# A change to a kernel

A Trainium2 kernel in Tile for eight cores. Each change is traced through the code before it is run; then its result is given, and at the end why.

## The inputs

From the reference program:

~~~python
kernel_name = 'mk_vit_tower_d1_tok_img256_94b556'
~~~

The reference program's inputs, by name, type and shape, before any split over the cores:

~~~text
x: bfloat16 [8, 3, 512, 512]
L0_tok_Wp: bfloat16 [768, 256]
L0_tok_bp: bfloat16 [256]
L0_tok_W1: bfloat16 [2, 256]
L0_tok_b1: bfloat16 [256]
L0_tok_W2: bfloat16 [256, 256]
L0_tok_b2: bfloat16 [256]
L0_attn_ln_gamma: bfloat16 [256]
L0_attn_ln_beta: bfloat16 [256]
L0_attn_W_qkv: bfloat16 [768, 256]
L0_attn_W_gate: bfloat16 [256, 256]
L0_attn_b_gate: bfloat16 [256]
L0_attn_W_final: bfloat16 [256, 256]
L0_attn_b_final: bfloat16 [256]
L0_ffn_W1: bfloat16 [256, 1024]
L0_ffn_b1: bfloat16 [1024]
L0_ffn_Wg: bfloat16 [1024, 8]
L0_ffn_bg: bfloat16 [8]
L0_ffn_Wd: bfloat16 [8, 1024, 256]
L0_ffn_bd: bfloat16 [8, 256]
~~~

## The kernel

This version passes the check below.

~~~python
import concourse.bass as bass
import concourse.tile as tile
from concourse import mybir
from concourse.masks import make_identity
from concourse.kernels.custom_comms.operand import get_peer_info
from concourse.libnrt import PhysicalAddress, logical_to_physical_core_id
AF = mybir.ActivationFunctionType
ALU = mybir.AluOpType
AX = mybir.AxisListType
ET = mybir.EngineType
BF = mybir.dt.bfloat16
F32 = mybir.dt.float32
F16 = mybir.dt.float16
I32 = mybir.dt.int32
U16 = mybir.dt.uint16
PSUM = bass.MemoryType.PSUM
EPS = 1e-5
L_LO, L_HI = 1e-20, 1e30
def phys(arm, r):
    base = arm.logical - arm.logical % 8
    return PhysicalAddress.from_phys(logical_to_physical_core_id(base + r, arm.node_id_4), node_id=arm.node_id_4)
def HTs16(t):
    return t[:].bitcast(F16).rearrange("p a (t r) -> p a t r", r=2)
def input_shard_spec():
    return {"x": (("core_a", "core_b", "hbm"), None, None, None)}
def kernel(tc, ins, outs):
    nc = tc.nc
    out = outs[0]
    const = tc.alloc_tile_pool(name="const", bufs=1)
    V, S, G, PE = nc.vector, nc.scalar, nc.gpsimd, nc.tensor
    S.preload_act_table_set("natural_log_exp_and_others")
    mid = tc.alloc_tile_pool(name="mid", bufs=1)
    xpool = tc.alloc_tile_pool(name="xpool", bufs=1)
    wps = xpool.tile([128, 8, 256], BF, name="wps")
    wsrc = ins["L0_tok_Wp"].rearrange("(c py m s) d -> s (c py) m d", c=3, py=16, m=8, s=2)
    xs = xpool.tile([128, 32, 512], BF, name="xs")
    xin = ins["x"]
    on16 = const.tile([128, 128], F16, name="on16")
    V.memset(on16[:], 1.0)
    wz = xpool.tile([128, 512], F16, name="wz")
    V.memset(wz[:], 0.0)
    V.memset(wps[96:128].rearrange("p a b -> p (a b)").bitcast(F32), 0.0)
    xsz = xs[96:128].rearrange("p a b -> p (a b)").bitcast(F32)
    V.memset(xsz[:, 0:2048], 0.0)
    V.memset(xsz[:, 2048:4096], 0.0)
    def load_x(ch, s, eng):
        for c in range(3):
            p0 = s * 48 + c * 16
            src = xin[0, c].rearrange("(i py) w -> py i w", py=16)[:, ch * 8:(ch + 1) * 8, s:512]
            eng.dma_start(out=xs[p0:p0 + 16, ch * 8:(ch + 1) * 8, 0:512 - s], in_=src)
    vrow1 = const.tile([6, 128], BF, name="vrow1")
    vrows = const.tile([14, 128], BF, name="vrows")
    r = 0
    cols = {}
    for nm, src, n in [("w1", ins["L0_tok_W1"], 4), ("b1", ins["L0_tok_b1"], 2),
                       ("gam", ins["L0_attn_ln_gamma"], 2), ("bet", ins["L0_attn_ln_beta"], 2),
                       ("bg", ins["L0_attn_b_gate"], 2), ("fb1", ins["L0_ffn_b1"], 8)]:
        src = src.rearrange("k (c p) -> (k c) p", p=128) if len(src.shape) > 1 else src.rearrange("(c p) -> c p", p=128)
        if nm in ("w1", "b1"):
            nc.scalar.dma_start(out=vrow1[r:r + n, :], in_=src)
        else:
            G.dma_start(out=vrows[r - 6:r - 6 + n, :], in_=src)
        cols[nm] = r
        r += n
    nc.sync.dma_start(out=wps[0:48], in_=wsrc[0])
    nc.scalar.dma_start(out=wps[48:96], in_=wsrc[1])
    load_x(0, 0, nc.sync)
    load_x(0, 1, nc.scalar)
    w2 = xpool.tile([128, 2, 256], BF, name="w2")
    nc.sync.dma_start(out=w2[:], in_=ins["L0_tok_W2"].rearrange("(a p) c -> p a c", p=128))
    load_x(1, 0, nc.sync)
    load_x(1, 1, nc.sync)
    wqkv = xpool.tile([128, 8, 256], BF, name="wqkv")
    nc.sync.dma_start(out=wqkv[:, 0:6, :], in_=ins["L0_attn_W_qkv"].rearrange("(a p) c -> p a c", p=128))
    nc.sync.dma_start(out=wqkv[:, 6:8, :], in_=ins["L0_attn_W_gate"].rearrange("(a p) c -> p a c", p=128))
    for ch in range(2, 4):
        load_x(ch, 0, nc.sync)
        load_x(ch, 1, nc.sync)
    ident = const.tile([128, 128], BF, name="ident")
    make_identity(nc, ident[:])
    gidx = const.tile([128, 32], F32, name="gidx")
    G.iota(gidx[:], pattern=[[1, 32]], base=0, channel_multiplier=0, allow_small_or_imprecise_dtypes=True)
    rows = const.tile([2, 256], BF, name="rows")
    G.dma_start(out=rows[0:1, :], in_=ins["L0_tok_bp"].rearrange("(o d) -> o d", o=1))
    G.dma_start(out=rows[1:2, :], in_=ins["L0_tok_b2"].rearrange("(o d) -> o d", o=1))
    G.memset(xsz[:, 4096:8192], 0.0)
    bfin = const.tile([1, 256], BF, name="bfin")
    wfn = const.tile([128, 2, 256], BF, name="wfn")
    ffw1 = const.tile([128, 2, 1024], BF, name="ffw1")
    ffwg = const.tile([128, 8, 8], BF, name="ffwg")
    ffbg = const.tile([1, 8], BF, name="ffbg")
    ffbd = const.tile([8, 256], BF, name="ffbd")
    ffwd = const.tile([128, 8, 8, 256], BF, name="ffwd")
    def load_late():
        nc.sync.dma_start(out=wfn[:], in_=ins["L0_attn_W_final"].rearrange("(a p) c -> p a c", p=128))
        nc.sync.dma_start(out=bfin[:], in_=ins["L0_attn_b_final"].rearrange("(o d) -> o d", o=1))
        nc.sync.dma_start(out=ffw1[:], in_=ins["L0_ffn_W1"].rearrange("(a p) c -> p a c", p=128))
        nc.sync.dma_start(out=ffwg[:], in_=ins["L0_ffn_Wg"].rearrange("(a p) c -> p a c", p=128))
        nc.sync.dma_start(out=ffbg[:], in_=ins["L0_ffn_bg"].rearrange("(o d) -> o d", o=1))
        nc.sync.dma_start(out=ffbd[:], in_=ins["L0_ffn_bd"][:, :])
        wdsrc = ins["L0_ffn_Wd"].rearrange("e (k p) d -> p e k d", p=128)
        for k in range(4):
            nc.sync.dma_start(out=ffwd[:, 2 * k:2 * k + 2], in_=wdsrc[:, 2 * k:2 * k + 2])
    id16 = const.tile([128, 128], F16, name="id16")
    V.tensor_copy(id16[:], ident[:])
    ones = const.tile([2, 128], BF, name="ones")
    V.memset(ones[:], 1.0)
    onec = const.tile([128, 1], F32, name="onec")
    V.memset(onec[:], 1.0)
    eps1 = const.tile([128, 2], F32, name="eps1")
    V.memset(eps1[:, 0:1], EPS)
    V.memset(eps1[:, 1:2], EPS * EPS)
    hh = const.tile([128, 8, 256], F32, name="hh")
    n1s = const.tile([128, 8, 256], F16, name="n1s")
    R = const.tile([128, 8, 256], F32, name="R")
    qT = const.tile([128, 2, 1024], F16, name="qT")
    qz = mid.tile([128, 4, 2, 1024], F16, name="qz")
    kT = const.tile([128, 2, 1024], F16, name="kT")
    gT = const.tile([128, 2, 1024], F16, name="gT")
    vv = const.tile([128, 8, 256], F16, name="vv")
    aT = const.tile([128, 2, 1024], F16, name="aT")
    wfT = const.tile([128, 2, 256], BF, name="wfT")
    pv = const.tile([128, 20], F32, name="pv")
    hbg = const.tile([128, 2], F32, name="hbg")
    Lall = const.tile([128, 2, 8, 4], F32, name="Lall")
    nrm = mid.tile([128, 2, 1024], F16, name="nrm")
    n1T = mid.tile([128, 2, 1024], F16, name="n1T")
    wT = mid.tile([128, 2, 1024], BF, name="wT")
    hid = xpool.tile([128, 2, 1024], F16, name="hid")
    psO = tc.alloc_tile_pool(name="psO", bufs=1, space=PSUM)
    man = tc.manual_schedule(engines={ET.PE, ET.Activation})
    man.__enter__()
    accQ = psO.tile([128, 1024], F32, name="acc")
    qslot = [0]
    def qbank():
        qslot[0] ^= 1
        return accQ[:, qslot[0] * 512:qslot[0] * 512 + 512]
    def do_k(ch, gs, eng, pq=None):
        pq = qbank() if pq is None else pq
        cs = slice(ch * 256, ch * 256 + 256)
        for g in gs:
            for c in range(2):
                PE.matmul(pq[:, g * 256:(g + 1) * 256], lhsT=wT[:, c, 256 + g * 128:384 + g * 128], rhs=nrm[:, c, cs],
                          start=(c == 0), stop=(c == 1))
        src = pq[:, gs[0] * 256:(gs[-1] + 1) * 256].rearrange("p (g t) -> p g t", t=256)
        (S.copy if eng is S else V.tensor_copy)(kT[:, gs[0]:gs[-1] + 1, cs], src)
    def do_q(ch, eng):
        pq = qbank()
        cs = slice(ch * 256, ch * 256 + 256)
        for g in range(2):
            for c in range(2):
                PE.matmul(pq[:, g * 256:(g + 1) * 256], lhsT=wT[:, c, g * 128:128 + g * 128], rhs=nrm[:, c, cs],
                          start=(c == 0), stop=(c == 1))
        src = pq.rearrange("p (g t) -> p g t", t=256)
        if eng is S:
            S.mul(qT[:, :, cs], src, 32 ** -0.5)
        else:
            V.tensor_scalar(out=qT[:, :, cs], in0=src, scalar1=32 ** -0.5, scalar2=None, op0=ALU.mult)
    def pad_q(ch, eng):
        cs = slice(ch * 256, ch * 256 + 256)
        for h in range(4):
            hp = slice(32 * h, 32 * h + 32)
            eng.tensor_copy(qz[hp, h, :, cs], qT[hp, :, cs])
    def do_v(ch, eng):
        pq = qbank()
        for u in range(2):
            T = 2 * ch + u
            for c in range(2):
                PE.matmul(pq[:, u * 256:(u + 1) * 256], lhsT=nrm[:, c, T * 128:(T + 1) * 128], rhs=wT[:, c, 512:768],
                          start=(c == 0), stop=(c == 1))
        (S.copy if eng is S else V.tensor_copy)(vv[:, 2 * ch:2 * ch + 2, :], pq.rearrange("p (u d) -> p u d", u=2))
    def do_n1t(half):
        pq = qbank().bitcast(F16)
        for t4 in range(4):
            for c in range(2):
                PE.transpose(pq[:, c * 512 + t4 * 128:c * 512 + (t4 + 1) * 128], n1s[:, half * 4 + t4, c * 128:(c + 1) * 128], id16[:])
        V.tensor_copy(n1T[:, :, half * 512:half * 512 + 512], pq.rearrange("p (c t) -> p c t", c=2))
    def do_gate(half, g):
        pq = qbank()
        hs = slice(half * 512, half * 512 + 512)
        for c in range(2):
            PE.matmul(pq, lhsT=wT[:, c, 768 + g * 128:768 + (g + 1) * 128], rhs=n1T[:, c, hs], start=(c == 0), stop=(c == 1))
        S.activation(out=gT[:, g, hs], in_=pq, func=AF.Tanh, scale=0.5, bias=hbg[:, g:g + 1])
    def do_wf():
        pq = qbank().bitcast(BF)
        for c in range(2):
            for a in range(2):
                PE.transpose(pq[:, c * 256 + a * 128:c * 256 + (a + 1) * 128], wfn[:, a, c * 128:(c + 1) * 128], ident[:])
        V.tensor_scalar(out=wfT[:].rearrange("p a b -> p (a b)"), in0=pq[:, 0:512], scalar1=0.5, scalar2=None, op0=ALU.mult)
    with tc.tile_pool(name="psT", bufs=2, space=PSUM) as psT, \
         tc.tile_pool(name="psE", bufs=4, space=PSUM) as psE, \
         tc.tile_pool(name="wk", bufs=3) as wk:
        def warm(n, w=512):
            for _ in range(n):
                PE.matmul(qbank()[:, 0:w], lhsT=on16[:], rhs=wz[:, 0:w], start=True, stop=True)
        wzf = wz[:].bitcast(F32)
        for h in range(4):
            S.activation(out=qz[:, h].rearrange("p g t -> p (g t)").bitcast(F32).rearrange("p (a b) -> p a b", b=256),
                         in_=wzf.unsqueeze(1).to_broadcast([128, 4, 256]), func=AF.Copy)
        warm(7)
        pt = psT.tile([128, 1024], BF, name="pt")
        PE.transpose(pt[:, 0:6], vrow1[:, :], ident[0:6, 0:6])
        V.tensor_copy(pv[:, 0:6], pt[:, 0:6])
        V.tensor_scalar(out=gidx[:], in0=gidx[:], scalar1=1.0 / 31.0, scalar2=None, op0=ALU.mult)
        for c in range(2):
            pa = wk.tile([128, 32], F32, name="pa")
            pb = wk.tile([128, 32], F32, name="pb")
            V.tensor_scalar(out=pa[:], in0=gidx[:], scalar1=pv[:, cols["w1"] + c:cols["w1"] + c + 1],
                            scalar2=pv[:, cols["b1"] + c:cols["b1"] + c + 1], op0=ALU.mult, op1=ALU.add)
            V.tensor_scalar(out=pb[:], in0=gidx[:], scalar1=pv[:, cols["w1"] + 2 + c:cols["w1"] + 3 + c],
                            scalar2=None, op0=ALU.mult)
            tmp = wk.tile([128, 32, 32], F32, name="postmp")
            V.tensor_tensor(out=tmp[:], in0=pa[:].unsqueeze(2).to_broadcast([128, 32, 32]),
                            in1=pb[:].unsqueeze(1).to_broadcast([128, 32, 32]), op=ALU.add)
            V.tensor_scalar(out=hid[:, c, :], in0=tmp[:].rearrange("p a b -> p (a b)"), scalar1=0.0, scalar2=None, op0=ALU.max)
        pes, mvs, rss = {}, {}, {}
        def patch(ch):
            pes[ch] = psE.tile([128, 2, 256], F32, name="pe")
            for u in range(2):
                T = 2 * ch + u
                for m in range(8):
                    lhsT = xs[:, T * 4:(T + 1) * 4, :].rearrange("p i (j x) -> p (i j) x", x=16)[:, :, 2 * m]
                    PE.matmul(pes[ch][:, u, :], lhsT=lhsT, rhs=wps[:, m, :], start=(u == 0 and m == 0), stop=False)
        def pos(ch):
            for u in range(2):
                T = 2 * ch + u
                for c in range(2):
                    PE.matmul(pes[ch][:, u, :], lhsT=hid[:, c, T * 128:(T + 1) * 128], rhs=w2[:, c, :], start=False, stop=False)
                PE.matmul(pes[ch][:, u, :], lhsT=ones[0:2, 0:128], rhs=rows[0:2, :], start=False, stop=(u == 1))
        def norms(ch, fill=None):
            mv = wk.tile([128, 2, 2], F32, name="mv")
            for u in range(2):
                T = 2 * ch + u
                st = wk.tile([128, 6], F32, name="st")
                V.bn_stats(st[:], pes[ch][:, u, :])
                V.bn_aggr(mv[:, u, :], st[:])
            S.copy(hh[:, 2 * ch:2 * ch + 2, :], pes[ch][:])
            if fill:
                fill()
            ln = wk.tile([128, 2, 2], F32, name="ln")
            S.activation(out=ln[:, 1, :], in_=mv[:, :, 1], func=AF.Ln, scale=1.0 + EPS, bias=eps1[:, 1:2])
            S.activation(out=ln[:, 0, :], in_=mv[:, :, 1], func=AF.Ln, scale=1.0, bias=eps1[:, 0:1])
            rs = wk.tile([128, 2, 2], F32, name="rs")
            S.activation(out=rs[:], in_=ln[:], func=AF.Exp, scale=-0.5)
            mvs[ch], rss[ch] = mv, rs
            for u in range(2):
                T = 2 * ch + u
                G.tensor_scalar(out=n1s[:, T, :], in0=hh[:, T, :], scalar1=mv[:, u, 0:1], scalar2=rs[:, 0, u:u + 1], op0=ALU.subtract, op1=ALU.mult)
        def trans(ch):
            ptn = psT.tile([128, 1024], F16, name="pt")
            for u in range(2):
                T = 2 * ch + u
                n12 = wk.tile([128, 256], F16, name="n12")
                V.tensor_scalar(out=n12[:], in0=hh[:, T, :], scalar1=mvs[ch][:, u, 0:1], scalar2=rss[ch][:, 1, u:u + 1], op0=ALU.subtract, op1=ALU.mult)
                for c in range(2):
                    PE.transpose(ptn[:, c * 256 + u * 128:c * 256 + (u + 1) * 128], n12[:, c * 128:(c + 1) * 128], id16[:])
            for c in range(2):
                V.tensor_scalar(out=nrm[:, c, ch * 256:(ch + 1) * 256], in0=ptn[:, c * 256:(c + 1) * 256],
                                scalar1=pv[:, cols["gam"] + c:cols["gam"] + c + 1],
                                scalar2=pv[:, cols["bet"] + c:cols["bet"] + c + 1], op0=ALU.mult, op1=ALU.add)
        warm(6)
        patch(0)
        pt = psT.tile([128, 1024], BF, name="pt")
        PE.transpose(pt[:, 32:46], vrows[:, :], ident[0:14, 0:14])
        V.tensor_copy(pv[:, 6:20], pt[:, 32:46])
        V.tensor_scalar(out=hbg[:], in0=pv[:, cols["bg"]:cols["bg"] + 2], scalar1=0.5, scalar2=None, op0=ALU.mult)
        patch(1)
        pos(0)
        norms(0)
        pos(1)
        norms(1)
        patch(2)
        pos(2)
        norms(2)
        trans(0)
        patch(3)
        pos(3)
        pw = []
        for c in range(2):
            pw.append(psT.tile([128, 1024], BF, name="pt"))
            for a in range(8):
                PE.transpose(pw[c][:, a * 128:(a + 1) * 128], wqkv[:, a, c * 128:(c + 1) * 128], ident[:])
        norms(3, lambda: S.copy(wT[:, 0, 0:512], pw[0][:, 0:512]))
        S.copy(wT[:, 1, 0:512], pw[1][:, 0:512])
        for c in range(2):
            V.tensor_copy(wT[:, c, 512:1024], pw[c][:, 512:1024])
        warm(2)
        trans(1)
        pk = lambda: psE.tile([128, 2, 256], F32, name="pe")[:].rearrange("p a b -> p (a b)")
        do_k(0, (0, 1), S, pk())
        do_q(0, S)
        warm(2)
        trans(2)
        do_k(1, (0, 1), S, pk())
        warm(2)
        do_k(2, (0, 1), S, pk())
        S.preload_act_table_set("exp_and_others")
        warm(2)
        trans(3)
        do_k(3, (0,), S, pk())
        pad_q(0, V)
        warm(2)
    xpool.release()
    load_late()
    kw = dict(allow_small_or_imprecise_dtypes=True)
    w8 = const.tile([128, 8], F32, name="w8")
    G.iota(w8[:], pattern=[[-1, 8]], base=8, channel_multiplier=0, **kw)
    m128 = const.tile([128, 8], F32, name="m128")
    G.iota(m128[:], pattern=[[128, 8]], base=0, channel_multiplier=0, **kw)
    tokv = const.tile([128, 8], F32, name="tokv")
    G.iota(tokv[:], pattern=[[128, 8]], base=-1024, channel_multiplier=1, **kw)
    pcol = const.tile([128, 1], F32, name="pcol")
    G.iota(pcol[:], pattern=[[0, 1]], base=0, channel_multiplier=1, **kw)
    s15 = const.tile([1, 15], F32, name="s15")
    G.iota(s15[:], pattern=[[1, 15]], base=0, channel_multiplier=0, **kw)
    iq = const.tile([128, 128], F16, name="iq")
    G.iota(iq[:], pattern=[[0, 8], [1, 16]], base=0, channel_multiplier=0, **kw)
    i16 = const.tile([128, 120], F16, name="i16")
    G.iota(i16[:], pattern=[[1, 120]], base=0, channel_multiplier=0, **kw)
    su = const.tile([128, 128], F16, name="su")
    G.iota(su[:], pattern=[[1, 128]], base=0, channel_multiplier=0, **kw)
    V.tensor_scalar(out=su[:], in0=su[:], scalar1=pcol[:, 0:1], scalar2=None, op0=ALU.is_gt)
    M1 = const.tile([128, 9, 8], F16, name="M1")
    V.memset(M1[:], 0.0)
    man.__exit__(None, None, None)
    man = tc.manual_schedule(engines={ET.PE, ET.Activation, ET.DVE})
    man.__enter__()
    psS = tc.alloc_tile_pool(name="psS", bufs=3, space=PSUM, reuse_waits="tile")
    with tc.tile_pool(name="ep", bufs=24) as ep, \
         tc.tile_pool(name="ej", bufs=2) as ej, \
         tc.tile_pool(name="sm", bufs=4) as sm:
        Es, accs, vss = {}, {}, {}
        window = {0: lambda: (do_q(1, V), pad_q(1, G)), 1: lambda: do_v(0, V), 13: lambda: do_v(1, V), 14: lambda: do_k(3, (1,), V), 2: lambda: (do_q(2, V), pad_q(2, G)), 3: lambda: (do_q(3, V), pad_q(3, G)),
                  4: lambda: do_v(2, V), 5: lambda: do_v(3, V), 6: lambda: do_n1t(0), 7: lambda: do_gate(0, 0),
                  8: lambda: do_gate(0, 1), 9: lambda: do_n1t(1), 10: lambda: do_gate(1, 0), 11: lambda: do_gate(1, 1),
                  12: do_wf}
        def pv_mm(u):
            gi, j = u // 2, u % 2
            g, it = gi // 8, gi % 8
            if it == 0 and j == 0:
                accs[g] = psO.tile([128, 1024], F32, name="acc")
            if j == 0:
                rL = sm.tile([128, 4], F32, name="rL")
                V.reciprocal(rL[:], Lall[:, g, it, :])
                vs = sm.tile([128, 4, 32], BF, name="vs")
                V.tensor_tensor(out=vs[:], in0=vv[:, it, g * 128:(g + 1) * 128].rearrange("p (h d) -> p h d", h=4),
                                in1=rL[:].unsqueeze(2).to_broadcast([128, 4, 32]), op=ALU.mult)
                vss[(g, it)] = vs
            for h in range(4):
                PE.matmul(accs[g][32 * h:32 * h + 32, j * 512:(j + 1) * 512], lhsT=vss[(g, it)][:, h, :],
                          rhs=Es[(g, it, h)][:, j * 512:(j + 1) * 512], start=(it == 0), stop=(it == 7))
            if it == 7:
                js = slice(j * 512, j * 512 + 512)
                V.scalar_tensor_tensor(out=aT[:, g, js], in0=gT[:, g, js], scalar=1.0, in1=accs[g][:, js], op0=ALU.add, op1=ALU.mult)
        def row_sum(n):
            junk = ej.tile([128, 1024], BF, name="junk")
            V.tensor_scalar(out=junk[:], in0=Es[(n // 32, (n // 4) % 8, n % 4)][:], scalar1=1.0, scalar2=None, op0=ALU.mult, op1=ALU.add,
                            accum_out=Lall[:, n // 32, (n // 4) % 8, n % 4:n % 4 + 1])
        u, sn, dve = 0, 0, 0.0
        for n in range(64):
            g, it, h = n // 32, (n // 4) % 8, n % 4
            hp = slice(32 * h, 32 * h + 32)
            sp = psS.tile([128, 1024], F32, name="sp")
            for j in range(2):
                PE.matmul(sp[:, j * 512:(j + 1) * 512], lhsT=qz[:, h, g, it * 128:(it + 1) * 128],
                          rhs=kT[:, g, j * 512:(j + 1) * 512], start=True, stop=True)
            E = ep.tile([128, 1024], BF, name="E")
            if n < 62:
                S.activation(out=E[:], in_=sp[:], func=AF.Exp)
            else:
                S.activation(out=E[:], in_=sp[:], func=AF.Exp, accum_out=Lall[:, g, it, h:h + 1])
            Es[(g, it, h)] = E
            if n in window:
                window[n]()
                dve += 0.65
            while sn <= n - 3 and dve + 0.65 <= (n + 1) * 0.9:
                row_sum(sn)
                sn += 1
                dve += 0.65
            dve = max(dve, (n - 1) * 0.9)
            q = u // 2
            if n >= 16 and sn > 4 * q + 3 and n >= 4 * q + 8 and (n % 4 < 2 or q < (n - 12) // 4):
                pv_mm(u)
                u += 1
            if n >= 16 and n % 2 == 0 and n // 2 - 8 < 8:
                T = n // 2 - 8
                G.tensor_tensor(out=R[:, T, :], in0=hh[:, T, :], in1=n1s[:, T, :], op=ALU.add)
        while sn < 62:
            row_sum(sn)
            sn += 1
        S.preload_act_table_set("natural_log_exp_and_others")
        Lf = Lall[:].rearrange("p a b c -> p (a b c)")
        flag = const.tile([1, 1], I32, name="flag")
        cl = sm.tile([128, 64], F32, name="cl")
        V.tensor_scalar(out=cl[:], in0=Lf, scalar1=L_LO, scalar2=L_HI, op0=ALU.max, op1=ALU.min)
        V.tensor_tensor(out=cl[:], in0=cl[:], in1=Lf, op=ALU.not_equal)
        while u < 32:
            pv_mm(u)
            u += 1
        pf = psS.tile([128, 1024], F32, name="sp")
        PE.matmul(pf[0:1, 0:64], lhsT=onec[:], rhs=cl[:], start=True, stop=True)
        V.tensor_reduce(out=flag[:], in_=pf[0:1, 0:64], axis=AX.X, op=ALU.max)
    man.__exit__(None, None, None)
    psS.release()
    psO.release()
    mid.release()
    fv = nc.values_load(flag[0:1, 0:1], min_val=0, max_val=128)
    with tc.If(fv > 0):
        with tc.tile_pool(name="fps", bufs=1, space=PSUM) as fps, tc.tile_pool(name="fb", bufs=1) as fb:
            for g in range(2):
                zz = fb.tile([128, 512], BF, name="zz")
                V.memset(zz[:], 0.0)
                acc = fps.tile([128, 1024], F32, name="facc")
                for j in range(2):
                    PE.matmul(acc[:, j * 512:(j + 1) * 512], lhsT=zz[:, 0:128], rhs=zz[:], start=True, stop=True)
                oacc = fb.tile([128, 1024], F32, name="oacc")
                V.tensor_copy(oacc[:], acc[:])
                with tc.For_i(0, 8) as it:
                    qs = fb.tile([128, 128], F16, name="qs")
                    V.tensor_copy(qs[:], qT[:, g, bass.ds(it * 128, 128)])
                    vsl = fb.tile([128, 128], F16, name="vsl")
                    V.tensor_copy(vsl[:], vv[:, bass.ds(it, 1), g * 128:(g + 1) * 128].rearrange("p o c -> p (o c)"))
                    fL = fb.tile([128, 4], F32, name="fL")
                    fm = fb.tile([128, 4], F32, name="fm")
                    fvs = fb.tile([128, 4, 32], BF, name="fvs")
                    fo = fps.tile([128, 1024], F32, name="fo")
                    for h in range(4):
                        hp = slice(32 * h, 32 * h + 32)
                        sp = fps.tile([128, 1024], F32, name="fsp")
                        for j in range(2):
                            PE.matmul(sp[:, j * 512:(j + 1) * 512], lhsT=qs[hp, :],
                                      rhs=kT[hp, g, j * 512:(j + 1) * 512], start=True, stop=True)
                        V.tensor_reduce(out=fm[:, h:h + 1], in_=sp[:], axis=AX.X, op=ALU.max, negate=True)
                        E = fb.tile([128, 1024], BF, name="fE")
                        S.activation(out=E[:], in_=sp[:], func=AF.Exp, bias=fm[:, h:h + 1], scale=1.0, accum_out=fL[:, h:h + 1])
                        V.reciprocal(fL[:, h:h + 1], fL[:, h:h + 1])
                        V.tensor_scalar(out=fvs[:, h, :], in0=vsl[:, hp], scalar1=fL[:, h:h + 1], scalar2=None, op0=ALU.mult)
                        for j in range(2):
                            PE.matmul(fo[hp, j * 512:(j + 1) * 512], lhsT=fvs[:, h, :], rhs=E[:, j * 512:(j + 1) * 512],
                                      start=True, stop=True)
                    V.tensor_tensor(out=oacc[:], in0=oacc[:], in1=fo[:], op=ALU.add)
                V.scalar_tensor_tensor(out=aT[:, g, :], in0=gT[:, g, :], scalar=1.0, in1=oacc[:], op0=ALU.add, op1=ALU.mult)
    post = tc.alloc_tile_pool(name="post", bufs=1)
    H2 = post.tile([128, 8, 256], F32, name="H2")
    n2T = post.tile([128, 2, 1024], F16, name="n2T")
    HT = post.tile([128, 4, 1024], F32, name="HT")
    with tc.tile_pool(name="psA", bufs=2, space=PSUM, reuse_waits="tile") as psA, \
         tc.tile_pool(name="psB", bufs=2, space=PSUM, reuse_waits="tile") as psB, \
         tc.tile_pool(name="psC", bufs=2, space=PSUM, reuse_waits="tile") as psC, \
         tc.tile_pool(name="psL", bufs=1, space=PSUM, reuse_waits="tile") as psL, \
         tc.tile_pool(name="wk2", bufs=3) as wk:
        lg = psL.tile([128, 8, 8], F32, name="lg")
        with tc.manual_schedule(engines={ET.Activation}):
            for half in range(2):
                ptn = psB.tile([128, 1024], F16, name="ptn")
                mv = wk.tile([128, 4, 2], F32, name="mv2")
                for t4 in range(4):
                    T = half * 4 + t4
                    pa = psA.tile([128, 256], F32, name="pa")
                    PE.matmul(pa[:], lhsT=ones[0:1, 0:128], rhs=bfin[0:1, :], start=True, stop=False)
                    for g in range(2):
                        PE.matmul(pa[:], lhsT=aT[:, g, T * 128:(T + 1) * 128], rhs=wfT[:, g, :], start=False, stop=(g == 1))
                    V.tensor_tensor(out=H2[:, T, :], in0=pa[:], in1=R[:, T, :], op=ALU.add)
                    st = wk.tile([128, 6], F32, name="st2")
                    V.bn_stats(st[:], H2[:, T, :])
                    V.bn_aggr(mv[:, t4, :], st[:])
                ln = wk.tile([128, 4], F32, name="ln2")
                S.activation(out=ln[:], in_=mv[:, :, 1], func=AF.Ln, scale=1.0, bias=eps1[:, 0:1])
                rs = wk.tile([128, 4], F32, name="rs2")
                S.activation(out=rs[:], in_=ln[:], func=AF.Exp, scale=-0.5)
                for t4 in range(4):
                    T = half * 4 + t4
                    n2 = wk.tile([128, 256], F16, name="n2")
                    V.tensor_scalar(out=n2[:], in0=H2[:, T, :], scalar1=mv[:, t4, 0:1], scalar2=rs[:, t4:t4 + 1], op0=ALU.subtract, op1=ALU.mult)
                    for c in range(2):
                        PE.transpose(ptn[:, c * 512 + t4 * 128:c * 512 + (t4 + 1) * 128], n2[:, c * 128:(c + 1) * 128], id16[:])
                hs = slice(half * 512, half * 512 + 512)
                V.tensor_copy(n2T[:, :, hs], ptn[:].rearrange("p (c t) -> p c t", c=2))
            for half in range(2):
                hs = slice(half * 512, half * 512 + 512)
                for k in range(8):
                    ph = psC.tile([128, 512], F32, name="ph")
                    for c in range(2):
                        PE.matmul(ph[:], lhsT=ffw1[:, c, k * 128:(k + 1) * 128], rhs=n2T[:, c, hs], start=(c == 0), stop=(c == 1))
                    S.activation(out=HTs16(HT)[:, k // 2, hs, k % 2], in_=ph[:], func=AF.Gelu, bias=pv[:, cols["fb1"] + k:cols["fb1"] + k + 1], scale=1.0)
                for t4 in range(4):
                    T = half * 4 + t4
                    for k in range(8):
                        PE.matmul(lg[:, T, :], lhsT=HTs16(HT)[:, k // 2, T * 128:(T + 1) * 128, k % 2], rhs=ffwg[:, k, :], start=(k == 0), stop=False)
                    PE.matmul(lg[:, T, :], lhsT=ones[0:1, 0:128], rhs=ffbg[0:1, :], start=False, stop=True)
        ob = post.tile([128, 8, 256], BF, name="ob")
        def warm(n, w=512):
            for _ in range(n):
                wm = psC.tile([128, 512], F32, name="ph")
                PE.matmul(wm[:, 0:w], lhsT=on16[:], rhs=n2T[:, 0, 0:w], start=True, stop=True)
        with tc.manual_schedule(engines={ET.PE}):
            mx = wk.tile([128, 8], F32, name="mx")
            V.tensor_reduce(out=mx[:], in_=lg[:], axis=AX.X, op=ALU.max)
            dl = wk.tile([128, 8, 8], F32, name="dl")
            V.tensor_tensor(out=dl[:], in0=lg[:], in1=mx[:].unsqueeze(2).to_broadcast([128, 8, 8]), op=ALU.subtract)
            cc = wk.tile([128, 8, 8], F32, name="cc")
            V.scalar_tensor_tensor(out=cc[:], in0=dl[:], scalar=0.0, in1=w8[:].unsqueeze(1).to_broadcast([128, 8, 8]),
                                   op0=ALU.is_equal, op1=ALU.mult)
            cm = wk.tile([128, 8], F32, name="cm")
            V.tensor_reduce(out=cm[:], in_=cc[:], axis=AX.X, op=ALU.max)
            V.tensor_tensor(out=M1[:, 0:8, :], in0=cc[:], in1=cm[:].unsqueeze(2).to_broadcast([128, 8, 8]), op=ALU.is_equal)
            ex = wk.tile([128, 8, 8], F32, name="ex")
            S.activation(out=ex[:], in_=dl[:], func=AF.Exp)
            warm(3)
            rx = psL.tile([128, 192], F32, name="rx")
            rk = rx[:, 0:72].rearrange("p (t e) -> p t e", e=8)
            PE.matmul(rk, lhsT=su[:], rhs=M1[:], start=True, stop=False)
            for T in range(8):
                PE.matmul(rk[:, T + 1:9, :], lhsT=on16[:], rhs=M1[:, T:T + 1, :].to_broadcast([128, 8 - T, 8]),
                          start=False, stop=(T == 7))
            warm(8)
            cnt = wk.tile([128, 8], F32, name="cnt")
            V.tensor_copy(cnt[:], rk[:, 8, :])
            gt = wk.tile([128, 8, 8], F32, name="gt")
            V.tensor_tensor(out=gt[:], in0=cnt[:].unsqueeze(2).to_broadcast([128, 8, 8]),
                            in1=m128[:].unsqueeze(1).to_broadcast([128, 8, 8]), op=ALU.is_gt)
            tl = wk.tile([128, 8], F32, name="tl")
            V.tensor_reduce(out=tl[:], in_=gt[:], axis=AX.X, op=ALU.add)
            en = wk.tile([128, 8], F32, name="en")
            V.tensor_tensor_scan(out=en[:], data0=tl[:], data1=tl[:], initial=0.0, op0=ALU.add, op1=ALU.bypass)
            sb = wk.tile([128, 8], F32, name="sb")
            V.tensor_tensor(out=sb[:], in0=en[:], in1=tl[:], op=ALU.subtract)
            V.tensor_scalar(out=sb[:], in0=sb[:], scalar1=128.0, scalar2=None, op0=ALU.mult)
            t1 = wk.tile([128, 8, 8], F32, name="t1")
            V.tensor_tensor(out=t1[:], in0=rk[:, 0:8, :], in1=sb[:].unsqueeze(1).to_broadcast([128, 8, 8]), op=ALU.add)
            V.tensor_tensor(out=t1[:], in0=t1[:], in1=M1[:, 0:8, :], op=ALU.mult)
            slot = wk.tile([128, 8], F32, name="slot")
            V.tensor_reduce(out=slot[:], in_=t1[:], axis=AX.X, op=ALU.add)
            hi = wk.tile([128, 8], F32, name="hi")
            V.tensor_scalar(out=hi[:], in0=slot[:], scalar1=-7.5, scalar2=0.0625, op0=ALU.add, op1=ALU.mult)
            V.tensor_scalar(out=hi[:], in0=hi[:], scalar1=12582912.0, scalar2=12582912.0, op0=ALU.add, op1=ALU.subtract)
            low = wk.tile([128, 8], F32, name="low")
            V.scalar_tensor_tensor(out=low[:], in0=hi[:], scalar=-16.0, in1=slot[:], op0=ALU.mult, op1=ALU.add)
            ce = wk.tile([1, 15, 8], F32, name="ce")
            V.tensor_tensor(out=ce[:], in0=en[0:1, :].unsqueeze(1).to_broadcast([1, 15, 8]),
                            in1=s15[:].unsqueeze(2).to_broadcast([1, 15, 8]), op=ALU.is_le)
            ef = wk.tile([1, 15], F32, name="ef")
            V.tensor_reduce(out=ef[:], in_=ce[:], axis=AX.X, op=ALU.add)
            ei = post.tile([1, 15], I32, name="ei")
            V.tensor_scalar(out=ei[:], in0=ef[:], scalar1=7.0, scalar2=None, op0=ALU.min)
            _, evs = nc.values_load_multi_w_load_instructions(
                ei[0:1, :], engines=[ET.PE], min_val=0, max_val=7,
                skip_runtime_bounds_check_because="a count of at most 8 experts clamped to 7 just above")
            LOW = post.tile([128, 8, 128], F16, name="LOW")
            SCV = post.tile([128, 8, 120], F16, name="SCV")
            ix = rx[:, 72:192]
            for T in range(8):
                V.tensor_scalar(out=LOW[:, T, :], in0=iq[:], scalar1=low[:, T:T + 1], scalar2=None, op0=ALU.is_equal)
                V.tensor_scalar(out=SCV[:, T, :], in0=i16[:], scalar1=hi[:, T:T + 1], scalar2=tokv[:, T:T + 1],
                                op0=ALU.is_equal, op1=ALU.mult)
                if T:
                    warm(1, 256)
                PE.matmul(ix, lhsT=LOW[:, T, :], rhs=SCV[:, T, :], start=(T == 0), stop=(T == 7))
            idx = post.tile([128, 120], U16, name="idx")
            for hf in range(2):
                V.tensor_scalar(out=idx[:, hf * 60:(hf + 1) * 60], in0=ix[:, hf * 60:(hf + 1) * 60], scalar1=1024.0, scalar2=1023.0,
                                op0=ALU.add, op1=ALU.min)
            sloti = post.tile([128, 8], I32, name="sloti")
            V.tensor_copy(sloti[:], slot[:])
            sm_ = wk.tile([128, 8], F32, name="sm_")
            V.tensor_reduce(out=sm_[:], in_=ex[:], axis=AX.X, op=ALU.add)
            pr = post.tile([128, 8], F32, name="pr")
            V.reciprocal(pr[:], sm_[:])
            M1p = post.tile([128, 8, 8], F16, name="M1p")
            V.tensor_tensor(out=M1p[:], in0=M1[:, 0:8, :], in1=pr[:].unsqueeze(2).to_broadcast([128, 8, 8]), op=ALU.mult)
            warm(4)
    HTs = post.tile([128, 4, 1920], F32, name="HTs")
    yd = tc.dram_tile([1920, 256], BF, name="yd")
    yg = post.tile([128, 8, 256], BF, name="yg")
    with tc.tile_pool(name="psY", bufs=5, space=PSUM, reuse_waits="tile") as psY, \
         tc.tile_pool(name="psM", bufs=1, space=PSUM, reuse_waits="tile") as psM, \
         tc.tile_pool(name="wk3", bufs=4) as wk, tc.manual_schedule(engines={ET.PE}):
        for hf in range(2):
            tiles = list(range(7)) if hf == 0 else list(range(7, 15))
            pys = {}
            for kp in range(4):
                G.indirect_copy(HTs[:, kp, hf * 960:(hf + 1) * 960], HT[:, kp, :], idx[:, hf * 60:(hf + 1) * 60], True)
                for st in tiles:
                    if kp == 0 and (st - tiles[0]) % 2 == 0:
                        pys[st] = psY.tile([128, 2, 256], F32, name="py")
                    s0 = st - (st - tiles[0]) % 2
                    for par in range(2):
                        PE.matmul(pys[s0][:, st - s0, :], lhsT=HTs16(HTs)[:, kp, st * 128:(st + 1) * 128, par],
                                  rhs=ffwd[:, bass.ds(evs[st], 1), 2 * kp + par, :].rearrange("p o c -> p (o c)"),
                                  start=(kp == 0 and par == 0 and st == s0),
                                  stop=(kp == 3 and par == 1 and (st > s0 or st == tiles[-1])))
                if hf == 0:
                    if kp == 0:
                        mt = psM.tile([8, 1024], F16, name="mt")
                        for T in range(8):
                            PE.transpose(mt[:, T * 128:(T + 1) * 128], M1p[:, T, :], id16[:])
                        M1T = post.tile([8, 1024], F16, name="M1T")
                        V.tensor_copy(M1T[:], mt[:])
                    else:
                        for T2 in ([0], [1], [2, 3])[kp - 1]:
                            pb = psM.tile([128, 512], F32, name="pb")
                            for u in range(2):
                                T = T2 * 2 + u
                                PE.matmul(pb[:, u * 256:(u + 1) * 256], lhsT=M1T[:, T * 128:(T + 1) * 128], rhs=ffbd[:, :], start=True, stop=True)
                            H2p = H2[:, 2 * T2:2 * T2 + 2, :].rearrange("p a b -> p (a b)")
                            V.tensor_tensor(out=H2p, in0=pb[:], in1=H2p, op=ALU.add)
            for s0 in tiles[::2]:
                n = min(2, tiles[-1] + 1 - s0)
                ys = wk.tile([128, 2, 256], BF, name="ys")
                for u in range(n):
                    if u:
                        S.copy(ys[:, u, :], pys[s0][:, u, :])
                    else:
                        V.tensor_copy(ys[:, u, :], pys[s0][:, u, :])
                nc.sync.dma_start(out=yd[s0 * 128:(s0 + n) * 128, :].rearrange("(u p) d -> p u d", p=128), in_=ys[:, 0:n, :])
    every = post.tile([128, 4, 7, 2, 256], BF, name="every")
    outv = out[:, :, :].rearrange("r (t p) d -> p t r d", p=128)
    with tc.collective(replica_groups=[list(range(8))], shared_outs=[every[:]], sems=4) as cc:
        for q in range(4):
            for T in (2 * q, 2 * q + 1):
                G.indirect_dma_start(out=yg[:, T, :], out_offset=None, in_=yd[:, :],
                                     in_offset=bass.IndirectOffsetOnAxis(ap=sloti[:, T:T + 1], axis=0))
                V.scalar_tensor_tensor(out=ob[:, T, :], in0=yg[:, T, :], scalar=pr[:, T:T + 1], in1=H2[:, T, :],
                                       op0=ALU.mult, op1=ALU.add)
            for arm in tc.SwitchCoreId([ET.Pool, ET.SP], n=256):
                rank = arm.logical % 8
                pa0 = phys(arm, 0)
                if rank != 0:
                    peer = get_peer_info(arm.pa, pa0)
                    cc.remote_dma(every[:, q, rank - 1], ob[:, 2 * q:2 * q + 2, :], remote_sem=cc.sems[q],
                                  pid=peer.peer_pid, routing_id=peer.peer_routing_id, dma_engine_mask=peer.peer_dma_mask)
                else:
                    if q == 0:
                        cc.wait_entry_barrier(synchronizes=[every[:]])
                    inc = sum(get_peer_info(phys(arm, r), pa0).peer_dma_mask.bit_count() for r in range(1, 8))
                    cc.wait_inc(cc.sems[q], inc, acquire=[every[:, q]])
                    for T in (2 * q, 2 * q + 1):
                        nc.sync.dma_start(out=outv[:, T, 0, :], in_=ob[:, T, :])
                    for T in (2 * q, 2 * q + 1):
                        nc.sync.dma_start(out=outv[:, T, 1:8, :], in_=every[:, q, :, T % 2, :])
    post.release()
    const.release()
~~~

## The check

Each version is built for the chip and then run in the instruction-level simulator with its race detector on. The run must end, and the outputs must be finite and agree with the reference within bounds. A version can fail by a data race, a semaphore race, a deadlock, NaN or inf, wrong values, a read of memory that it has not written, or a refusal by the build. The simulator fills memory that was never written with NaN and refuses most reads of bytes that still belong to an earlier tile. Tile gives a tile its slot at its first write; tiles of one tag take their slots in the order in which the code first writes them, while other ready work may be reordered; a deadlock over slots is found when the kernel is built.

## Change 1, to the kernel above

~~~diff
--- before.py
+++ after.py
@@ -130,11 +130,10 @@
     psO = tc.alloc_tile_pool(name="psO", bufs=1, space=PSUM)
     man = tc.manual_schedule(engines={ET.PE, ET.Activation})
     man.__enter__()
-    accQ = psO.tile([128, 1024], F32, name="acc")
     qslot = [0]
     def qbank():
         qslot[0] ^= 1
-        return accQ[:, qslot[0] * 512:qslot[0] * 512 + 512]
+        return (psO.tile([128, 512], F32, name="acc0") if qslot[0] == 0 else psO.tile([128, 512], F32, name="acc1"))[:]
     def do_k(ch, gs, eng, pq=None):
         pq = qbank() if pq is None else pq
         cs = slice(ch * 256, ch * 256 + 256)
@@ -192,7 +191,8 @@
          tc.tile_pool(name="wk", bufs=3) as wk:
         def warm(n, w=512):
             for _ in range(n):
-                PE.matmul(qbank()[:, 0:w], lhsT=on16[:], rhs=wz[:, 0:w], start=True, stop=True)
+                wm = psO.tile([128, 512], F32, name="acc1")
+                PE.matmul(wm[:, 0:w], lhsT=on16[:], rhs=wz[:, 0:w], start=True, stop=True)
         wzf = wz[:].bitcast(F32)
         for h in range(4):
             S.activation(out=qz[:, h].rearrange("p g t -> p (g t)").bitcast(F32).rearrange("p (a b) -> p a b", b=256),
@@ -282,14 +282,15 @@
                 PE.transpose(pw[c][:, a * 128:(a + 1) * 128], wqkv[:, a, c * 128:(c + 1) * 128], ident[:])
         norms(3, lambda: S.copy(wT[:, 0, 0:512], pw[0][:, 0:512]))
         S.copy(wT[:, 1, 0:512], pw[1][:, 0:512])
-        for c in range(2):
-            V.tensor_copy(wT[:, c, 512:1024], pw[c][:, 512:1024])
         warm(2)
         trans(1)
         pk = lambda: psE.tile([128, 2, 256], F32, name="pe")[:].rearrange("p a b -> p (a b)")
         do_k(0, (0, 1), S, pk())
+        qslot[0] = 1
         do_q(0, S)
         warm(2)
+        for c in range(2):
+            S.copy(wT[:, c, 512:1024], pw[c][:, 512:1024])
         trans(2)
         do_k(1, (0, 1), S, pk())
         warm(2)
@@ -337,8 +338,8 @@
         def pv_mm(u):
             gi, j = u // 2, u % 2
             g, it = gi // 8, gi % 8
-            if it == 0 and j == 0:
-                accs[g] = psO.tile([128, 1024], F32, name="acc")
+            if it == 0:
+                accs[(g, j)] = psO.tile([128, 512], F32, name="acc0") if j == 0 else psO.tile([128, 512], F32, name="acc1")
             if j == 0:
                 rL = sm.tile([128, 4], F32, name="rL")
                 V.reciprocal(rL[:], Lall[:, g, it, :])
@@ -347,11 +348,11 @@
                                 in1=rL[:].unsqueeze(2).to_broadcast([128, 4, 32]), op=ALU.mult)
                 vss[(g, it)] = vs
             for h in range(4):
-                PE.matmul(accs[g][32 * h:32 * h + 32, j * 512:(j + 1) * 512], lhsT=vss[(g, it)][:, h, :],
+                PE.matmul(accs[(g, j)][32 * h:32 * h + 32, :], lhsT=vss[(g, it)][:, h, :],
                           rhs=Es[(g, it, h)][:, j * 512:(j + 1) * 512], start=(it == 0), stop=(it == 7))
             if it == 7:
                 js = slice(j * 512, j * 512 + 512)
-                V.scalar_tensor_tensor(out=aT[:, g, js], in0=gT[:, g, js], scalar=1.0, in1=accs[g][:, js], op0=ALU.add, op1=ALU.mult)
+                V.scalar_tensor_tensor(out=aT[:, g, js], in0=gT[:, g, js], scalar=1.0, in1=accs[(g, j)][:], op0=ALU.add, op1=ALU.mult)
         def row_sum(n):
             junk = ej.tile([128, 1024], BF, name="junk")
             V.tensor_scalar(out=junk[:], in0=Es[(n // 32, (n // 4) % 8, n % 4)][:], scalar1=1.0, scalar2=None, op0=ALU.mult, op1=ALU.add,
~~~

### Trace

1. The hunks, in order.
 - Hunk 1: the single tile `accQ` (tag "acc", two banks) goes. `qbank()` now makes a one-bank tile per call, tag "acc0" or "acc1", by `qslot`, in `psO` with bufs=1.
 - Hunk 2: `warm` makes its own "acc1" tile `wm` and no longer toggles `qslot`.
 - Hunk 3: the copies `wT[:, c, 512:1024] <- pw[c][:, 512:1024]` leave the place before `trans(1)`, move behind `do_q(0, S)` and `warm(2)`, and change from VectorE to ScalarE. `qslot[0] = 1` is added before `do_q(0, S)`.
 - Hunks 4 and 5: `pv_mm` uses two one-bank tiles `accs[(g, 0)]` (acc0) and `accs[(g, 1)]` (acc1) in place of one two-bank tile. The matmul and the `aT` read drop the column offset.

2. Hunk 1, space. A [128, 512] F32 tile is 2 KiB per partition, one bank. Tags acc0 and acc1 with bufs=1 make two banks, as `accQ` did. Then `psT` is 2 x 1 bank (1024 two-byte elements are 2 KiB) and `psE` is 4 x 1 bank: 2 + 2 + 4 = 8. Later `psS` holds 3 x 2 = 6 banks beside the 2 of `psO`: 8 again. The Trainium skill gives 8 banks per partition, so both phases fit.

3. Hunk 1, types. `qbank()` returns `tile[:]`, an AP, as the old slice was. `do_n1t` bitcasts it to F16 (1024 columns; it writes c*512 + t4*128, up to 1024). `do_wf` bitcasts to BF and uses 512 of 1024 columns. `do_k(3, (1,), V)` writes columns 256:512 and reads `pq[:, 256:512]` only. No unwritten column is read.

4. Hunk 2. Each `wm` is written by one matmul and never read, so its release hangs on that matmul alone. `warm(7)` writes acc1 seven times, each after the previous one on the same engine. Can a `warm` block on an acc1 tile with a later ScalarE reader? Before the window only `do_q(0, S)` calls `qbank`: `do_k(0..3)` are given `pk()`. With `qslot[0] = 1` the toggle gives 0, hence acc0. The `warm(2)` after it is on acc1 and meets only earlier `wm` tiles. This closes.

5. Window calls. After `do_q(0, S)`, `qslot` is 0. At n=0 `do_q(1, V)` toggles to 1, acc1; n=1 `do_v(0)` is acc0; n=2 `do_q(2)` is acc1, and so on. Each tile is written by PE, then read by V or S within the same call, before the tag's next tile is made. Each next first write waits on an instruction earlier in the order of its engine, so it can be met.

6. Hunks 4 and 5. For u=0 (g=0, it=0, j=0) acc0 is made; for u=1 acc1 is made. Keys (0,0) and (0,1) exist for it=1..7, since u = 2*gi + j. At u=14 (it=7, j=0) the `aT` read of acc0 is issued; at u=15 that of acc1. At u=16 (g=1, it=0, j=0) a new acc0 waits for the read of u=14, earlier in the V order. Window users end at n=14, while `pv_mm` starts at n>=16. The four heads write 32-partition slices of one bank, each with `start=(it == 0)`; the skill's PSUM page makes the zero region bank x quadrants, so the four starts do not clear each other. These hunks close.

7. Hunk 3, operands. `S.copy(wT[:, c, 512:1024], pw[c][:, 512:1024])` has ScalarE read bf16 from PSUM and write SBUF; the PSUM page allows a ScalarE read of any dtype at an element-aligned address. The bytes of `pw[c]` come from the eight PE transposes. `wT[:, c, 512:1024]` is read by `do_v`, which runs in the window at n=1 and later, and by `do_gate` at n=7 and later. K and Q use columns 0:512 only. So no read of `wT` precedes its write in program order.

8. Hunk 3, slots of tag "pt". `psT` has bufs=2. Tiles in order: `pt` (vrow1), `pt` (vrows), `ptn` of `trans(0)`, `pw[0]`, `pw[1]`, `ptn` of `trans(1)`, `ptn` of `trans(2)`, `ptn` of `trans(3)`. When `pw[0]` and `pw[1]` have been written, they hold both slots. The `ptn` of `trans(1)` takes its slot at its first write, `PE.transpose(ptn[:, ...], n12[...], id16[:])`, which needs one `pw` released. A release depends on all of the tile's accessors.

9. Accessors of `pw[0]`: eight transposes; `S.copy(wT[:, 0, 0:512], ...)` inside `norms(3, ...)`; and now the S.copy of 512:1024 placed after `do_q(0, S)` and `warm(2)`. `pw[1]` is alike. Question: can those late copies run before the transposes of `trans(1)`? Their data are ready, so only the order of ScalarE matters.

10. That order: `man = tc.manual_schedule(engines={ET.PE, ET.Activation})` is entered before all this and left after `xpool.release()`, so both PE and ScalarE keep the code's order. On ScalarE: `S.copy(wT[:, 1, 0:512], ...)`, then the `kT` copy of `do_k(0, (0, 1), S, pk())`, then `S.mul(qT...)` of `do_q(0, S)`, then the two late copies. On PE: `warm(2)`, transposes of `trans(1)`, matmuls of `do_k(0)`, matmuls of `do_q(0)`, `warm(2)`, transposes of `trans(2)`.

11. Following the chain:
 - The `trans(1)` transposes wait for a "pt" slot, that is, for a late S.copy from `pw[0]` or `pw[1]`.
 - Both late copies stand on ScalarE behind the `kT` copy of `do_k(0)`.
 - That copy reads `pk()`'s bank, written by the `do_k(0)` matmuls.
 - Those matmuls stand on PE behind the `trans(1)` transposes.
 The chain returns to its start. Could the other slot serve? Both `pw` tiles have a late reader, so neither is free. In the version before, the copies were on VectorE ahead of `trans(1)`, DVE being outside this manual schedule, with no wait on PE work later than the `pw` transposes; that is what opened the cycle.

12. Could it show as a stale read instead, with `ptn` overwriting `pw`? The slot is granted only after release, which waits for all accessors, so no overwrite takes place; the scheduler simply finds nothing issuable. No data decide it.

13. Weighing. Banks, accumulator tags, the `warm` tiles and the `pv_mm` split all hold. The moved copies close a cycle between the fixed orders of PE and ScalarE over the two "pt" slots, on every schedule and at build time, ahead of anything the simulator could report. The forecast is a deadlock found while the kernel is built.

Verdict before the run: it deadlocks (chance of passing: 3 in 100).

### Result

The version deadlocked.

~~~text
concourse.bass_interp.DeadlockException: Deadlock detected!
Tile n12_483 (needed by I-484, InstTensorScalarPtr from kernel.py::254) is waiting for a slot of tag 'n12' (without tag= or offset=, a tile's tag is its name) of pool 'wk' (bufs=3); all of that tag's slots are held by n12_450, n12_454, n12_479.
Tile pt_449 (needed by I-452, InstMatmult from kernel.py::256) is waiting for a slot of tag 'pt' (without tag= or offset=, a tile's tag is its name) of pool 'psT' (bufs=2); all of that tag's slots are held by pt_410, pt_419.
If the tiles on a line above must be live at the same time, raise bufs= for their tag or give some of them another tag.
Core 0, ins I-453, InstMatmult from kernel.py::256 deadlocked waiting for instruction I-452, InstMatmult from kernel.py::256 to start in instruction I-453
Core 0, ins I-456, InstMatmult from kernel.py::256 deadlocked waiting for instruction I-453, InstMatmult from kernel.py::256 to start in instruction I-456
Core 0, ins I-458, InstTensorScalarPtr from kernel.py::258 deadlocked waiting for instruction I-452, InstMatmult from kernel.py::256 to complete in instruction I-458
Core 0, ins I-458, InstTensorScalarPtr from kernel.py::258 deadlocked waiting for instruction I-456, InstMatmult from kernel.py::256 to complete in instruction I-458
Core 0, ins I-458, InstTensorScalarPtr from kernel.py::258 deadlocked waiting for instruction I-457, InstMatmult from /opt
~~~

## Trying a fix

Step 11 found this cycle. The message's `pt_449` is the `ptn` of `trans(1)`; the holders `pt_410` and `pt_419` are `pw[0]` and `pw[1]`, bufs=2. `n12_483` is queued behind it. One `pw` must be freed before `trans(1)`, so only its ScalarE copy moves up.

~~~diff
--- before.py
+++ after.py
@@ -283,4 +283,5 @@
         norms(3, lambda: S.copy(wT[:, 0, 0:512], pw[0][:, 0:512]))
         S.copy(wT[:, 1, 0:512], pw[1][:, 0:512])
+        S.copy(wT[:, 0, 512:1024], pw[0][:, 512:1024])
         warm(2)
         trans(1)
@@ -290,6 +291,5 @@
         do_q(0, S)
         warm(2)
-        for c in range(2):
-            S.copy(wT[:, c, 512:1024], pw[c][:, 512:1024])
+        S.copy(wT[:, 1, 512:1024], pw[1][:, 512:1024])
         trans(2)
         do_k(1, (0, 1), S, pk())
~~~

`pw[0]` now has its last reader on ScalarE ahead of the `kT` copy of `do_k(0)`, so `trans(1)` gets its slot. `pw[1]` has its last reader before `trans(2)` in the code, behind work that only needs `trans(1)`. Bank counts stay 2 + 2 + 4 = 8, and `wT` is complete before `do_v(0)`. The remaining risk is a fault in the one-bank accumulator tiles that the build deadlock hid; their order was recounted and closes. Chance of passing: 88 in 100.

The patched version passed the check.

The run confirms that freeing `pw[0]` before `trans(1)` ends the deadlock; the patched version was not run on a chip. The patch cures the fault, giving up only the late place of the `pw[0]` copy. By the same slot count, moving up `pw[1]`'s instead should serve; that was not run. "behind work that only needs `trans(1)`" is false: that work reads `nrm` from `trans(0)` and `wT`, and follows `trans(1)` by PE order. No run tested the accumulator hunks alone.

## Why change 1 failed

A "pt" slot is free only after its tile's last access; a reader on an engine in fixed order must not stand behind work that follows the first write of a tile that can get no slot until that reader has run. Here both slots had such a reader; with `pw[0]` freed early, `pw[1]`'s reader may stand behind work that follows `trans(1)`. This comes from the code and the message. Before the change, `V.tensor_copy` read these columns ahead of `trans(1)`, on an engine outside the manual schedule, with no wait on later PE work.

On a chip. The build stops while the instructions are being ordered, so no program exists and nothing reaches a chip.

The trace in hindsight. The forecast was right, and by the real cause. Step 11 decided it, on the slot count of step 8 and the engine order of step 10, and the message and the patched version bear these steps out. The doubts closed in steps 4 to 6, on the "acc0" and "acc1" tiles, were not settled by the first result, since the build stopped earlier; the patched version keeps those tiles and passes the check, which tests them together with the other hunks.

To carry over. When a read of a PSUM tile moves later onto an engine whose order a manual schedule fixes, count the tag's slots and check that the read does not stand behind work that follows, by data or by engine order, the first write of a tile that has no other slot to take.
